# Gather holds on the Pool queue, interactions split per PSUM bank, and a reordered last tile across the tensor, scalar and vector engines

A Trainium2 kernel in raw Bass, reviewed for correctness before it was run.

## The reference

~~~python
import numpy as np
import jax
import jax.numpy as jnp
def _softmax(x, axis=-1):
    return jax.nn.softmax(x, axis=axis)
def _gelu(x):
    return jax.nn.gelu(x, approximate=True)
def _silu(x):
    return jax.nn.silu(x)
def _sigmoid(x):
    return jax.nn.sigmoid(x)
def _layernorm(x, axis=-1, eps=1e-05):
    m = jnp.mean(x, axis=axis, keepdims=True)
    v = jnp.var(x, axis=axis, keepdims=True)
    return (x - m) / jnp.sqrt(v + eps)
def _scatter_add(tgt, idx, src, axis=0):
    return tgt.at[idx].add(src)
def _segment_sum(src, seg, n):
    return jax.ops.segment_sum(src, seg, n)
kernel_name = 'mk_rec_standalone_d1_rec_r8_21c91a'
def setup_inputs(seed: int=0):
    np.random.seed(seed)
    _w = jnp.asarray
    def _rec_inputs():
        import jax
        import jax.numpy as jnp
        _rk = jax.random.key(seed)
        r_dense = -0.00338568 + 1.0005 * jax.random.normal(jax.random.fold_in(_rk, 1), (512, 13), jnp.float32)
        r_sparse_idx = jnp.stack([jax.random.randint(jax.random.fold_in(jax.random.fold_in(_rk, 2), 0), (512,), 2, 12500, jnp.int32), jax.random.randint(jax.random.fold_in(jax.random.fold_in(_rk, 2), 1), (512,), 1, 99999, jnp.int32), jax.random.randint(jax.random.fold_in(jax.random.fold_in(_rk, 2), 2), (512,), 0, 12500, jnp.int32), jax.random.randint(jax.random.fold_in(jax.random.fold_in(_rk, 2), 3), (512,), 5, 12500, jnp.int32), jax.random.randint(jax.random.fold_in(jax.random.fold_in(_rk, 2), 4), (512,), 20, 99993, jnp.int32), jax.random.randint(jax.random.fold_in(jax.random.fold_in(_rk, 2), 5), (512,), 0, 99993, jnp.int32), jax.random.randint(jax.random.fold_in(jax.random.fold_in(_rk, 2), 6), (512,), 2, 99999, jnp.int32), jax.random.randint(jax.random.fold_in(jax.random.fold_in(_rk, 2), 7), (512,), 2, 99995, jnp.int32), jax.random.randint(jax.random.fold_in(jax.random.fold_in(_rk, 2), 8), (512,), 0, 99999, jnp.int32), jax.random.randint(jax.random.fold_in(jax.random.fold_in(_rk, 2), 9), (512,), 2, 99986, jnp.int32), jax.random.randint(jax.random.fold_in(jax.random.fold_in(_rk, 2), 10), (512,), 4, 99999, jnp.int32), jax.random.randint(jax.random.fold_in(jax.random.fold_in(_rk, 2), 11), (512,), 15, 99999, jnp.int32), jax.random.randint(jax.random.fold_in(jax.random.fold_in(_rk, 2), 12), (512,), 0, 99989, jnp.int32), jax.random.randint(jax.random.fold_in(jax.random.fold_in(_rk, 2), 13), (512,), 5, 99990, jnp.int32), jax.random.randint(jax.random.fold_in(jax.random.fold_in(_rk, 2), 14), (512,), 2, 99996, jnp.int32), jax.random.randint(jax.random.fold_in(jax.random.fold_in(_rk, 2), 15), (512,), 3, 99994, jnp.int32), jax.random.randint(jax.random.fold_in(jax.random.fold_in(_rk, 2), 16), (512,), 0, 99998, jnp.int32), jax.random.randint(jax.random.fold_in(jax.random.fold_in(_rk, 2), 17), (512,), 13, 99998, jnp.int32), jax.random.randint(jax.random.fold_in(jax.random.fold_in(_rk, 2), 18), (512,), 10, 12498, jnp.int32), jax.random.randint(jax.random.fold_in(jax.random.fold_in(_rk, 2), 19), (512,), 0, 99999, jnp.int32), jax.random.randint(jax.random.fold_in(jax.random.fold_in(_rk, 2), 20), (512,), 0, 99995, jnp.int32), jax.random.randint(jax.random.fold_in(jax.random.fold_in(_rk, 2), 21), (512,), 1, 99998, jnp.int32), jax.random.randint(jax.random.fold_in(jax.random.fold_in(_rk, 2), 22), (512,), 1, 99997, jnp.int32), jax.random.randint(jax.random.fold_in(jax.random.fold_in(_rk, 2), 23), (512,), 2, 99989, jnp.int32), jax.random.randint(jax.random.fold_in(jax.random.fold_in(_rk, 2), 24), (512,), 6, 12500, jnp.int32), jax.random.randint(jax.random.fold_in(jax.random.fold_in(_rk, 2), 25), (512,), 2, 99995, jnp.int32)], axis=1)
        return (r_dense, r_sparse_idx)
    r_dense, r_sparse_idx = _rec_inputs()
    def _L0_rec_setup():
        import jax, jax.numpy as jnp
        import numpy as np
        B, NF, D, V, NDENSE = (2048, 26, 64, 12500, 13)
        key = jax.random.key(seed)
        ks = jax.random.split(key, 16)
        s = 0.05
        return {'dense': jax.random.normal(ks[0], (B, NDENSE), jnp.float32), 'sparse_idx': jax.random.randint(ks[1], (B, NF), 0, V), 'emb_tables': jax.random.normal(ks[2], (NF, V, D), jnp.float32) * s, 'dw1': jax.random.normal(ks[3], (NDENSE, D), jnp.float32) * s, 'db1': jnp.zeros((D,), jnp.float32), 'dw2': jax.random.normal(ks[4], (D, D), jnp.float32) * s, 'db2': jnp.zeros((D,), jnp.float32), 'ow1': jax.random.normal(ks[5], ((NF + 1) * D + NF * (NF + 1) // 2, 512), jnp.float32) * s, 'ob1': jnp.zeros((512,), jnp.float32), 'ow2': jax.random.normal(ks[6], (512, 256), jnp.float32) * s, 'ob2': jnp.zeros((256,), jnp.float32), 'ow3': jax.random.normal(ks[7], (256, 128), jnp.float32) * s, 'ob3': jnp.zeros((128,), jnp.float32), 'ow4': jax.random.normal(ks[8], (128, 1), jnp.float32) * s, 'ob4': jnp.zeros((1,), jnp.float32)}
    _L0_rec_all = _L0_rec_setup()
    _L0_rec_in = {k: v for k, v in _L0_rec_all.items() if k in ('emb_tables', 'dw1', 'db1', 'dw2', 'db2', 'ow1', 'ob1', 'ow2', 'ob2', 'ow3', 'ob3', 'ow4', 'ob4')}
    del _L0_rec_all
    return {'r_dense': r_dense, 'r_sparse_idx': r_sparse_idx, 'L0_rec_emb_tables': _L0_rec_in['emb_tables'], 'L0_rec_dw1': _L0_rec_in['dw1'], 'L0_rec_db1': _L0_rec_in['db1'], 'L0_rec_dw2': _L0_rec_in['dw2'], 'L0_rec_db2': _L0_rec_in['db2'], 'L0_rec_ow1': _L0_rec_in['ow1'], 'L0_rec_ob1': _L0_rec_in['ob1'], 'L0_rec_ow2': _L0_rec_in['ow2'], 'L0_rec_ob2': _L0_rec_in['ob2'], 'L0_rec_ow3': _L0_rec_in['ow3'], 'L0_rec_ob3': _L0_rec_in['ob3'], 'L0_rec_ow4': _L0_rec_in['ow4'], 'L0_rec_ob4': _L0_rec_in['ob4']}
def reference(r_dense, r_sparse_idx, L0_rec_emb_tables, L0_rec_dw1, L0_rec_db1, L0_rec_dw2, L0_rec_db2, L0_rec_ow1, L0_rec_ob1, L0_rec_ow2, L0_rec_ob2, L0_rec_ow3, L0_rec_ob3, L0_rec_ow4, L0_rec_ob4):
    import jax
    import jax.numpy as jnp
    def _L0_rec_ref(dense, sparse_idx, emb_tables, dw1, db1, dw2, db2, ow1, ob1, ow2, ob2, ow3, ob3, ow4, ob4):
        import jax, jax.numpy as jnp
        import numpy as np
        B, NF, D, V, NDENSE = (2048, 26, 64, 12500, 13)
        h = jax.nn.relu(dense @ dw1 + db1)
        dense_emb = jax.nn.relu(h @ dw2 + db2)
        f_ids = jnp.arange(emb_tables.shape[0])[None, :]
        sparse_emb = emb_tables[f_ids, sparse_idx]
        emb = jnp.concatenate([dense_emb[:, None, :], sparse_emb], axis=1)
        inter = jnp.einsum('bfd,bgd->bfg', emb, emb)
        iu0, iu1 = jnp.triu_indices(emb.shape[1], k=1)
        pairs = inter[:, iu0, iu1]
        z = jnp.concatenate([emb.reshape(emb.shape[0], -1), pairs], axis=1)
        z = jax.nn.relu(z @ ow1 + ob1)
        z = jax.nn.relu(z @ ow2 + ob2)
        z = jax.nn.relu(z @ ow3 + ob3)
        return z @ ow4 + ob4
    y = _L0_rec_ref(r_dense, r_sparse_idx, L0_rec_emb_tables, L0_rec_dw1, L0_rec_db1, L0_rec_dw2, L0_rec_db2, L0_rec_ow1, L0_rec_ob1, L0_rec_ow2, L0_rec_ob2, L0_rec_ow3, L0_rec_ob3, L0_rec_ow4, L0_rec_ob4)
    return y
_drawn_inputs = setup_inputs
def setup_inputs(seed=0):
    import zlib
    import numpy as np
    out = dict(_drawn_inputs(seed))
    spreads = {'L0_rec_db1': (0.0, 0.1),
     'L0_rec_db2': (0.0, 0.1),
     'L0_rec_ob1': (0.0, 0.1),
     'L0_rec_ob2': (0.0, 0.1),
     'L0_rec_ob3': (0.0, 0.1)}
    factors = {}
    for name, (base, spread) in spreads.items():
        noise = np.random.default_rng([zlib.crc32(name.encode()), seed]).standard_normal(out[name].shape)
        drawn = base * np.exp(spread * noise) if base else spread * noise
        out[name] = jnp.asarray(drawn.astype(out[name].dtype))
    for name, factor in factors.items():
        out[name] = (out[name] * factor).astype(out[name].dtype)
    return out
~~~

## The kernel before

This version passed the check below.

~~~python
from contextlib import ExitStack
import concourse.bass as bass
from concourse import mybir
B = 512
NF = 26
V = 12500
D = 64
ND = 13
NE = NF + 1
H1, H2, H3 = 512, 256, 128
P = 128
TILES = B // P
LAST = TILES - 1
FIELD_CHUNKS = NF // 2
QUAD = 32
GROUPS = [(0, 4), (4, 8), (8, 12), (12, 13)]
NG = len(GROUPS)
SLOTS = 7
QUAD_SLOTS = [6, 6, 7, 7]
PLACES = 4 * SLOTS
DENSE_PLACE = SLOTS - 1
IDLE_PLACE = 2 * SLOTS - 1
EVEN_PLACE = 2 * SLOTS
ODD_PLACES = [0, 1, 2, 3, 7, 8, 9, 10, 4, 5, 11, 12, 27]
ONES_ROW = PLACES
CHUNKS = FIELD_CHUNKS + SLOTS
W_GROUP = 4
W_GROUPS = CHUNKS // W_GROUP
BANK_FROM = [0, P // 2, P]
EARLY = LAST * P
PACE = 256
Z1_STEPS = [(0, 1), (1, 2), (2, 4)]
K1 = H1 // P
LAYER2_STEPS = [[(0, 0)], [(0, 1), (1, 0), (1, 1)], [(0, 2), (0, 3), (1, 2), (1, 3)]]
DENSE_X, DENSE_W1, DENSE_W2, DENSE_B1, DENSE_B2 = 0, B, B + D, B + 2 * D, B + 2 * D + 1
DENSE_COLS = B + 2 * D + 2
IDENT, OW2, OW3 = 0, P, P + 4 * H2
OW4 = OW3 + 2 * H3
OB2, OB3, OB4 = OW4 + 1, OW4 + 3, OW4 + 4
SMALL_COLS = OW4 + 5
F32 = mybir.dt.float32
I32 = mybir.dt.int32
ACT = mybir.ActivationFunctionType
ALU = mybir.AluOpType
def place(field):
    return EVEN_PLACE + field // 2 if field % 2 == 0 else ODD_PLACES[field // 2]
def build(nc, idx, tables, dense_pack, small_pack, w1, out):
    with ExitStack() as ctx:
        def sb(name, shape, dt=F32):
            return ctx.enter_context(nc.sbuf_tensor(name, shape, dt))
        def ps(name, shape):
            return ctx.enter_context(nc.psum_tensor(name, shape, F32))
        def sem(name):
            return ctx.enter_context(nc.semaphore(name))
        idx_raw = sb("idx_raw", [P, TILES, NF], I32)
        idx_wrap = sb("idx_wrap", [P, TILES, NF], I32)
        idx_pos = sb("idx_pos", [P, TILES, NF], I32)
        table_base = sb("table_base", [P, TILES, NF], I32)
        rows = sb("rows", [P, TILES, NF], I32)
        gathered = sb("gathered", [P, TILES, NF, D])
        pace = sb("pace", [P, TILES * NF, PACE], mybir.dt.uint8)
        dense_sb = sb("dense_sb", [D, DENSE_COLS])
        small = sb("small", [P, SMALL_COLS])
        dense_h = sb("dense_h", [D, B])
        dense_emb = sb("dense_emb", [D, B])
        w = sb("w", [P, CHUNKS, H1])
        emb = sb("emb", [P, B, PLACES])
        pairs = sb("pairs", [P, TILES, SLOTS, P])
        z1 = sb("z1", [P, TILES, H1])
        z1t = sb("z1t", [P, K1, B])
        z2t = sb("z2t", [P, H2 // P, B])
        z3t = sb("z3t", [P, B])
        y = sb("y", [1, B])
        ident = small[:, IDENT:IDENT + P]
        ow2 = small[:, OW2:OW2 + 4 * H2].rearrange("p (k n) -> p k n", k=4)
        ow3 = small[:, OW3:OW3 + 2 * H3].rearrange("p (k n) -> p k n", k=2)
        ow4 = small[:, OW4:OW4 + 1]
        turned = [ps(f"turned{i}", [P, 512]) for i in range(2)]
        inter = [ps(f"inter{i}", [P, 512]) for i in range(2)]
        acc = [ps(f"acc{t}", [P, H1]) for t in range(TILES)]
        dense_mm1, dense_mm2 = inter[0][0:D, :], inter[1][0:D, :]
        idx_in = sem("idx_in")
        later_idx_in = sem("later_idx_in")
        base_made = sem("base_made")
        idx_step = sem("idx_step")
        rows_ready = sem("rows_ready")
        rows_done = sem("rows_done")
        dense_in = sem("dense_in")
        small_in = sem("small_in")
        w_in = [sem(f"w_in{i}") for i in range(W_GROUPS)]
        dense_mm = sem("dense_mm")
        dense_act = sem("dense_act")
        ones_set = sem("ones_set")
        group_in = [[sem(f"group_in{t}_{g}") for g in range(NG)] for t in range(TILES)]
        group_turned = sem("group_turned")
        kept_act = sem("kept_act")
        kept_dve = sem("kept_dve")
        dense_placed = sem("dense_placed")
        inter_done = sem("inter_done")
        moved_act = sem("moved_act")
        moved_dve = sem("moved_dve")
        acc_done = sem("acc_done")
        z1_done = sem("z1_done")
        z1_turn = sem("z1_turn")
        z1t_done = sem("z1t_done")
        z2_mm = sem("z2_mm")
        z2_act = sem("z2_act")
        z2_dve = sem("z2_dve")
        z3_mm = sem("z3_mm")
        z3_act = sem("z3_act")
        y_mm = sem("y_mm")
        y_done = sem("y_done")
        y_out = sem("y_out")
        block = ctx.enter_context(nc.Block())
        def tile_of(t):
            return slice(t * P, (t + 1) * P)
        def evens(t, g):
            c0, c1 = GROUPS[g]
            return emb[:, tile_of(t), EVEN_PLACE + c0:EVEN_PLACE + c1].rearrange("p b c -> p c b")
        def odds(t, g):
            c0, c1 = GROUPS[g]
            if g == 2:
                return emb[0:D, tile_of(t), 0:2 * SLOTS].rearrange("p b (h s) -> p h s b", s=SLOTS)[:, :, 4:6, :]
            first = ODD_PLACES[c0]
            return emb[0:D, tile_of(t), first:first + c1 - c0].rearrange("p b c -> p c b")
        def turned_odds(g):
            c0, c1 = GROUPS[g]
            bank = turned[g % 2][D:P, 0:(c1 - c0) * P]
            if g == 2:
                return bank.rearrange("p (h s b) -> p h s b", h=2, s=2)
            return bank.rearrange("p (c b) -> p c b", b=P)
        def turned_all(g):
            c0, c1 = GROUPS[g]
            return turned[g % 2][:, 0:(c1 - c0) * P].rearrange("p (c b) -> p c b", b=P)
        def move(copy, t, k, quads):
            b0, b1 = BANK_FROM[k:k + 2]
            bank = inter[k]
            for j in quads:
                for q in range(4):
                    top = QUAD_SLOTS[q]
                    src = bank[QUAD * j:QUAD * j + PLACES, 0:(b1 - b0) // 4 * PLACES] \
                        .rearrange("p (n g) -> p n g", g=PLACES)[:, :, SLOTS * q:SLOTS * q + top]
                    dst = pairs[QUAD * q:QUAD * q + PLACES, t, 0:top, b0:b1] \
                        .rearrange("p s (n j) -> p n s j", j=4)[:, :, :, j]
                    last = copy(dst, src)
            return last
        def z1_bank(t, step):
            return (inter[0], inter[1], turned[0])[step] if t == LAST else acc[t]
        @block.sync
        def _(sp):
            sp.dma_start(idx_raw[:, 0:1, :], idx[:, 0:1, :]).then_inc(idx_in, 16)
            sp.dma_start(idx_raw[:, 1:TILES, :], idx[:, 1:TILES, :]).then_inc(later_idx_in, 16)
            for g in range(W_GROUPS):
                groups = slice(g * W_GROUP, (g + 1) * W_GROUP)
                sp.dma_start(w[:, groups, :], w1[:, groups, :]).then_inc(w_in[g], 16)
            sp.wait_ge(y_done, 2)
            sp.dma_start(out, y[:]).then_inc(y_out, 16)
            sp.wait_ge(y_out, 16)
        @block.gpsimd
        def _(pool):
            nc.gpsimd.iota(table_base[:], pattern=[[0, TILES], [V, NF]], base=0,
                           channel_multiplier=0).then_inc(base_made, 1)
            pool.wait_ge(rows_ready, 1)
            for t in range(TILES):
                if t == 1:
                    pool.wait_ge(rows_done, 1)
                for g, (c0, c1) in enumerate(GROUPS):
                    for s in range(2 * c0, 2 * c1):
                        pool.indirect_dma_start(
                            out=gathered[:, t, s, :], out_offset=None, in_=tables,
                            in_offset=bass.IndirectOffsetOnAxis(ap=rows[:, t, s:s + 1], axis=0),
                        ).then_inc(group_in[t][g], 16)
                        nc.gpsimd.memset(pace[:, t * NF + s, :], 0)
        @block.tensor
        def _(pe):
            pe.wait_ge(dense_in, 16)
            nc.tensor.matmul(dense_mm1, dense_sb[0:ND, DENSE_W1:DENSE_W1 + D],
                             dense_sb[0:ND, DENSE_X:DENSE_X + B], start=True, stop=True).then_inc(dense_mm, 1)
            pe.wait_ge(dense_act, 1)
            nc.tensor.matmul(dense_mm2, dense_sb[:, DENSE_W2:DENSE_W2 + D],
                             dense_h[:], start=True, stop=True).then_inc(dense_mm, 1)
            pe.wait_ge(small_in, 16)
            def turn(t, g):
                c0, c1 = GROUPS[g]
                pe.wait_ge(group_in[t][g], 2 * (c1 - c0) * 16)
                if g >= 2:
                    kept(t, g - 2)
                elif t:
                    kept(t - 1, g + 2)
                for c in range(c0, c1):
                    mm = nc.tensor.transpose(turned[g % 2][:, (c - c0) * P:(c - c0 + 1) * P],
                                             gathered[:, t, 2 * c:2 * c + 2, :].rearrange("p f d -> p (f d)"), ident)
                mm.then_inc(group_turned, 1)
            def kept(t, g):
                pe.wait_ge(kept_dve if g % 2 else kept_act, t * 2 + g // 2 + 1)
            def field_products(t, g):
                if t == 0:
                    pe.wait_ge(w_in[g], 16)
                kept(t, g)
                for c in range(*GROUPS[g]):
                    nc.tensor.matmul(acc[t][:], emb[:, tile_of(t), place(2 * c)], w[:, c, :],
                                     start=(c == 0), stop=False)
            def interactions(t, banks=(0, 1)):
                if t == 0:
                    pe.wait_ge(dense_placed, 1)
                kept(t, 2)
                kept(t, 3)
                if t:
                    moved(t - 1)
                for k in banks:
                    for b in range(BANK_FROM[k], BANK_FROM[k + 1]):
                        j, n = b % 4, (b - BANK_FROM[k]) // 4
                        mm = nc.tensor.matmul(inter[k][QUAD * j:QUAD * j + PLACES, n * PLACES:(n + 1) * PLACES],
                                              emb[0:D, t * P + b, :], emb[0:D, t * P + b, :], start=True, stop=True)
                    mm.then_inc(inter_done, 1)
            def moved(t):
                pe.wait_ge(moved_act, t + 1)
                pe.wait_ge(moved_dve, t + 1)
            def pair_product(t):
                if t == 0:
                    pe.wait_ge(w_in[W_GROUPS - 2], 16)
                    pe.wait_ge(w_in[W_GROUPS - 1], 16)
                moved(t)
                for s in range(SLOTS):
                    mm = nc.tensor.matmul(acc[t][:], pairs[:, t, s, :], w[:, FIELD_CHUNKS + s, :],
                                          start=False, stop=(s == SLOTS - 1))
                mm.then_inc(acc_done, 1)
            def z1_to_features(t, steps):
                for step, (k0, k1) in enumerate(steps):
                    pe.wait_ge(z1_done, t + step + 1)
                    bank = z1_bank(t, step)
                    for k in range(k0, k1):
                        mm = nc.tensor.transpose(bank[:, k * P:(k + 1) * P],
                                                 z1[:, t, k * P:(k + 1) * P], ident)
                    mm.then_inc(z1_turn, 1)
            def layer2(samples, done, steps, banks):
                n = samples.stop - samples.start
                for step, products in enumerate(steps):
                    pe.wait_ge(z1t_done, done + step + 1)
                    for m, k in products:
                        mm = nc.tensor.matmul(banks[m][:, 0:n], ow2[:, k, m * P:(m + 1) * P],
                                              z1t[:, k, samples], start=(k == 0), stop=(k == K1 - 1))
                        if k == K1 - 1:
                            mm.then_inc(z2_mm, 1)
            def layer3(samples, part, bank):
                n = samples.stop - samples.start
                pe.wait_ge(z2_act, part + 1)
                nc.tensor.matmul(bank[:, 0:n], ow3[:, 0, :], z2t[:, 0, samples], start=True, stop=False)
                pe.wait_ge(z2_dve, part + 1)
                nc.tensor.matmul(bank[:, 0:n], ow3[:, 1, :], z2t[:, 1, samples], start=False, stop=True) \
                  .then_inc(z3_mm, 1)
            def layer4(samples, part, bank):
                n = samples.stop - samples.start
                pe.wait_ge(z3_act, part + 1)
                nc.tensor.matmul(bank[0:1, 0:n], ow4, z3t[:, samples], start=True, stop=True).then_inc(y_mm, 1)
            early, late = slice(0, EARLY), slice(EARLY, B)
            at_once = [(0, K1)]
            for t in range(TILES):
                if t:
                    interactions(t - 1)
                turn(t, 0)
                field_products(t, 0)
                if t:
                    pair_product(t - 1)
                    z1_to_features(t - 1, at_once)
                turn(t, 1)
                if t == LAST:
                    layer2(early, LAST - 1, [[(m, k) for m in range(2) for k in range(K1)]], (acc[0], acc[1]))
                field_products(t, 1)
                if t == LAST:
                    layer3(early, 0, acc[2])
                turn(t, 2)
                if t == LAST:
                    layer4(early, 0, acc[0])
                if t < LAST:
                    field_products(t, 2)
                turn(t, 3)
                if t < LAST:
                    field_products(t, 3)
            interactions(LAST, (0,))
            field_products(LAST, 2)
            interactions(LAST, (1,))
            field_products(LAST, 3)
            pair_product(LAST)
            z1_to_features(LAST, Z1_STEPS)
            layer2(late, LAST, LAYER2_STEPS, (acc[1], acc[2]))
            layer3(late, 1, turned[1])
            layer4(late, 1, inter[0])
        @block.scalar
        def _(act):
            act.dma_start(dense_sb[:], dense_pack).then_inc(dense_in, 16)
            act.dma_start(small[:], small_pack).then_inc(small_in, 16)
            act.wait_ge(dense_in, 16)
            act.wait_ge(dense_mm, 1)
            nc.scalar.activation(dense_h[:], dense_mm1, ACT.Relu,
                                 bias=dense_sb[:, DENSE_B1:DENSE_B1 + 1]).then_inc(dense_act, 1)
            act.wait_ge(dense_mm, 2)
            nc.scalar.activation(dense_emb[:], dense_mm2, ACT.Relu,
                                 bias=dense_sb[:, DENSE_B2:DENSE_B2 + 1]).then_inc(dense_act, 1)
            act.wait_ge(small_in, 16)
            def keep(t, g):
                act.wait_ge(group_turned, t * NG + g + 1)
                nc.scalar.activation(evens(t, g), turned_all(g), ACT.Copy)
                nc.scalar.activation(odds(t, g), turned_odds(g), ACT.Copy).then_inc(kept_act, 1)
            def moves(t):
                for k in range(2):
                    act.wait_ge(inter_done, t * 2 + k + 1)
                    last = move(lambda dst, src: nc.scalar.activation(dst, src, ACT.Copy), t, k, (0, 1))
                last.then_inc(moved_act, 1)
            def z1_relu(t, steps):
                act.wait_ge(acc_done, t + 1)
                for k0, k1 in steps:
                    nc.scalar.activation(z1[:, t, k0 * P:k1 * P], acc[t][:, k0 * P:k1 * P], ACT.Relu).then_inc(z1_done, 1)
            def z2_relu(samples, part, bank):
                act.wait_ge(z2_mm, part * 2 + 1)
                nc.scalar.activation(z2t[:, 0, samples], bank[:, 0:samples.stop - samples.start], ACT.Relu,
                                     bias=small[:, OB2:OB2 + 1]).then_inc(z2_act, 1)
            def z3_relu(samples, part, bank):
                act.wait_ge(z3_mm, part + 1)
                nc.scalar.activation(z3t[:, samples], bank[:, 0:samples.stop - samples.start], ACT.Relu,
                                     bias=small[:, OB3:OB3 + 1]).then_inc(z3_act, 1)
            act.wait_ge(ones_set, 2)
            act.wait_ge(dense_act, 2)
            nc.scalar.activation(emb[0:D, :, DENSE_PLACE], dense_emb[:], ACT.Copy)
            nc.scalar.activation(pairs[0:D, :, SLOTS - 1, :], dense_emb[:].rearrange("p (t b) -> p t b", b=P),
                                 ACT.Copy).then_inc(dense_placed, 1)
            early, late = slice(0, EARLY), slice(EARLY, B)
            at_once = [(0, K1)]
            for t in range(TILES):
                keep(t, 0)
                if t:
                    moves(t - 1)
                    z1_relu(t - 1, at_once)
                if t == LAST:
                    z2_relu(early, 0, acc[0])
                    z3_relu(early, 0, acc[2])
                keep(t, 2)
            moves(LAST)
            z1_relu(LAST, Z1_STEPS)
            z2_relu(late, 1, acc[1])
            z3_relu(late, 1, turned[1])
        @block.vector
        def _(dve):
            dve.wait_ge(idx_in, 16)
            def row_numbers(n, tiles, done):
                nc.vector.tensor_scalar(idx_wrap[:, tiles, :], idx_raw[:, tiles, :], 0, V, ALU.is_lt, ALU.mult) \
                  .then_inc(idx_step, 1)
                dve.wait_ge(idx_step, n + 1)
                nc.vector.scalar_tensor_tensor(idx_pos[:, tiles, :], idx_raw[:, tiles, :], -V,
                                               idx_wrap[:, tiles, :], ALU.max, ALU.add).then_inc(idx_step, 1)
                dve.wait_ge(idx_step, n + 2)
                dve.wait_ge(base_made, 1)
                nc.vector.scalar_tensor_tensor(rows[:, tiles, :], idx_pos[:, tiles, :], V - 1,
                                               table_base[:, tiles, :], ALU.min, ALU.add).then_inc(done, 1)
            row_numbers(0, slice(0, 1), rows_ready)
            dve.wait_ge(later_idx_in, 16)
            row_numbers(2, slice(1, TILES), rows_done)
            nc.vector.memset(pairs[:], 1.0).then_inc(ones_set, 1)
            nc.vector.memset(emb[:, :, IDLE_PLACE], 0.0).then_inc(ones_set, 1)
            dve.wait_ge(small_in, 16)
            def keep(t, g):
                dve.wait_ge(group_turned, t * NG + g + 1)
                nc.vector.tensor_copy(evens(t, g), turned_all(g))
                nc.vector.tensor_copy(odds(t, g), turned_odds(g)).then_inc(kept_dve, 1)
            def moves(t):
                for k in range(2):
                    dve.wait_ge(inter_done, t * 2 + k + 1)
                    last = move(nc.vector.tensor_copy, t, k, (2, 3))
                last.then_inc(moved_dve, 1)
            def z1_features(t, steps):
                for step, (k0, k1) in enumerate(steps):
                    dve.wait_ge(z1_turn, t + step + 1)
                    nc.vector.tensor_copy(z1t[:, k0:k1, tile_of(t)],
                                          z1_bank(t, step)[:, k0 * P:k1 * P].rearrange("p (k b) -> p k b", b=P)) \
                      .then_inc(z1t_done, 1)
            def z2_relu(samples, part, bank):
                dve.wait_ge(z2_mm, part * 2 + 2)
                nc.vector.tensor_scalar(z2t[:, 1, samples], bank[:, 0:samples.stop - samples.start],
                                        small[:, OB2 + 1:OB2 + 2], 0.0, ALU.add, ALU.max).then_inc(z2_dve, 1)
            def outputs(samples, part, bank):
                dve.wait_ge(y_mm, part + 1)
                nc.vector.tensor_scalar(y[:, samples], bank[0:1, 0:samples.stop - samples.start],
                                        small[0:1, OB4:OB4 + 1], None, ALU.add).then_inc(y_done, 1)
            early, late = slice(0, EARLY), slice(EARLY, B)
            at_once = [(0, K1)]
            for t in range(TILES):
                if t:
                    moves(t - 1)
                    z1_features(t - 1, at_once)
                keep(t, 1)
                if t == LAST:
                    z2_relu(early, 0, acc[1])
                    outputs(early, 0, acc[0])
                keep(t, 3)
            moves(LAST)
            z1_features(LAST, Z1_STEPS)
            z2_relu(late, 1, acc[2])
            outputs(late, 1, inter[0])
def lay_out(inputs):
    import numpy as np
    def given(name):
        return np.asarray(inputs[name])
    ow1 = given("L0_rec_ow1")
    w1 = np.zeros((P, CHUNKS, H1), ow1.dtype)
    fields = ow1[D:NE * D].reshape(FIELD_CHUNKS, P, H1)
    w1[:, 0:FIELD_CHUNKS] = fields.transpose(1, 0, 2)
    places = [DENSE_PLACE, *(place(s) for s in range(NF))]
    for g in range(1, NE):
        q, slot = divmod(places[g], SLOTS)
        for f in range(g):
            pair = NE * D + f * NE - f * (f + 1) // 2 + g - f - 1
            w1[QUAD * q + places[f], FIELD_CHUNKS + slot] = ow1[pair]
    w1[0:D, CHUNKS - 1] = ow1[0:D]
    w1[ONES_ROW, FIELD_CHUNKS] = given("L0_rec_ob1")
    dense_pack = np.zeros((D, DENSE_COLS), ow1.dtype)
    dense_pack[0:ND, DENSE_X:DENSE_X + B] = given("r_dense").T
    dense_pack[0:ND, DENSE_W1:DENSE_W1 + D] = given("L0_rec_dw1")
    dense_pack[:, DENSE_W2:DENSE_W2 + D] = given("L0_rec_dw2")
    dense_pack[:, DENSE_B1] = given("L0_rec_db1")
    dense_pack[:, DENSE_B2] = given("L0_rec_db2")
    small = np.zeros((P, SMALL_COLS), ow1.dtype)
    small[:, IDENT:IDENT + P] = np.eye(P, dtype=ow1.dtype)
    small[:, OW2:OW2 + 4 * H2] = given("L0_rec_ow2").reshape(4, P, H2).transpose(1, 0, 2).reshape(P, -1)
    small[:, OW3:OW3 + 2 * H3] = given("L0_rec_ow3").reshape(2, P, H3).transpose(1, 0, 2).reshape(P, -1)
    small[:, OW4:OW4 + 1] = given("L0_rec_ow4")
    small[:, OB2:OB2 + 2] = given("L0_rec_ob2").reshape(2, P).T
    small[:, OB3] = given("L0_rec_ob3")
    small[0, OB4] = given("L0_rec_ob4")[0]
    idx = given("r_sparse_idx").reshape(TILES, P, NF).transpose(1, 0, 2)
    return {
        "idx": np.ascontiguousarray(idx),
        "tables": given("L0_rec_emb_tables").reshape(NF * V, D),
        "dense_pack": dense_pack,
        "small_pack": small,
        "w1": w1,
    }
def kernel(**inputs):
    import concourse.bacc as bacc
    from concourse.bass_utils import run_bass_kernel_spmd
    nc = bacc.Bacc("TRN2", target_bir_lowering=False, num_devices=1)
    arrays = lay_out(inputs)
    args = [nc.dram_tensor(name, a.shape, mybir.dt.from_np(a.dtype), kind="ExternalInput").ap()
            for name, a in arrays.items()]
    out = nc.dram_tensor("out", (1, B), F32, kind="ExternalOutput").ap()
    build(nc, *args, out)
    got = run_bass_kernel_spmd(nc, [arrays], core_ids=[0])
    return got.results[0]["out"].reshape(B, 1)
~~~

## The change

The change keeps row gathers and the many small interaction matmuls out of each other's way. Pool stops after gathers 7 and 10 of each later tile until one bank of interactions is done, and the tensor engine starts that bank only once Pool has stopped. Interactions and moves are issued one bank at a time, so other work fits between the banks. In the last tile the early layers run before the final transposes, the copies of the last one-chunk group are shared between ScalarE and VectorE, and group 2's field products are spread between the interaction banks.

~~~diff
--- before.py
+++ after.py
@@ -28,8 +28,9 @@
 W_GROUPS = CHUNKS // W_GROUP
 BANK_FROM = [0, P // 2, P]
 EARLY = LAST * P
 PACE = 256
+HOLDS = [7, 10]
 Z1_STEPS = [(0, 1), (1, 2), (2, 4)]
 K1 = H1 // P
 LAYER2_STEPS = [[(0, 0)], [(0, 1), (1, 0), (1, 1)], [(0, 2), (0, 3), (1, 2), (1, 3)]]
 DENSE_X, DENSE_W1, DENSE_W2, DENSE_B1, DENSE_B2 = 0, B, B + D, B + 2 * D, B + 2 * D + 1
@@ -91,8 +92,9 @@
         dense_mm = sem("dense_mm")
         dense_act = sem("dense_act")
         ones_set = sem("ones_set")
         group_in = [[sem(f"group_in{t}_{g}") for g in range(NG)] for t in range(TILES)]
+        gathers_held = sem("gathers_held")
         group_turned = sem("group_turned")
         kept_act = sem("kept_act")
         kept_dve = sem("kept_dve")
         dense_placed = sem("dense_placed")
@@ -169,9 +171,12 @@
                         pool.indirect_dma_start(
                             out=gathered[:, t, s, :], out_offset=None, in_=tables,
                             in_offset=bass.IndirectOffsetOnAxis(ap=rows[:, t, s:s + 1], axis=0),
                         ).then_inc(group_in[t][g], 16)
-                        nc.gpsimd.memset(pace[:, t * NF + s, :], 0)
+                        paced = nc.gpsimd.memset(pace[:, t * NF + s, :], 0)
+                        if t and s in HOLDS:
+                            paced.then_inc(gathers_held, 1)
+                            pool.wait_ge(inter_done, 2 * (t - 1) + HOLDS.index(s) + 1)
         @block.tensor
         def _(pe):
             pe.wait_ge(dense_in, 16)
             nc.tensor.matmul(dense_mm1, dense_sb[0:ND, DENSE_W1:DENSE_W1 + D],
@@ -192,28 +197,32 @@
                                              gathered[:, t, 2 * c:2 * c + 2, :].rearrange("p f d -> p (f d)"), ident)
                 mm.then_inc(group_turned, 1)
             def kept(t, g):
                 pe.wait_ge(kept_dve if g % 2 else kept_act, t * 2 + g // 2 + 1)
-            def field_products(t, g):
+                if t == LAST and g == NG - 1:
+                    pe.wait_ge(kept_act, t * 2 + 3)
+            def field_products(t, g, chunks=None):
                 if t == 0:
                     pe.wait_ge(w_in[g], 16)
                 kept(t, g)
-                for c in range(*GROUPS[g]):
+                for c in range(*(chunks or GROUPS[g])):
                     nc.tensor.matmul(acc[t][:], emb[:, tile_of(t), place(2 * c)], w[:, c, :],
                                      start=(c == 0), stop=False)
-            def interactions(t, banks=(0, 1)):
-                if t == 0:
-                    pe.wait_ge(dense_placed, 1)
-                kept(t, 2)
-                kept(t, 3)
-                if t:
-                    moved(t - 1)
-                for k in banks:
-                    for b in range(BANK_FROM[k], BANK_FROM[k + 1]):
-                        j, n = b % 4, (b - BANK_FROM[k]) // 4
-                        mm = nc.tensor.matmul(inter[k][QUAD * j:QUAD * j + PLACES, n * PLACES:(n + 1) * PLACES],
-                                              emb[0:D, t * P + b, :], emb[0:D, t * P + b, :], start=True, stop=True)
-                    mm.then_inc(inter_done, 1)
+            def interactions(t, k):
+                if k == 0:
+                    if t == 0:
+                        pe.wait_ge(dense_placed, 1)
+                    kept(t, 2)
+                    kept(t, 3)
+                    if t:
+                        moved(t - 1)
+                if t < LAST:
+                    pe.wait_ge(gathers_held, 2 * t + k + 1)
+                for b in range(BANK_FROM[k], BANK_FROM[k + 1]):
+                    j, n = b % 4, (b - BANK_FROM[k]) // 4
+                    mm = nc.tensor.matmul(inter[k][QUAD * j:QUAD * j + PLACES, n * PLACES:(n + 1) * PLACES],
+                                          emb[0:D, t * P + b, :], emb[0:D, t * P + b, :], start=True, stop=True)
+                mm.then_inc(inter_done, 1)
             def moved(t):
                 pe.wait_ge(moved_act, t + 1)
                 pe.wait_ge(moved_dve, t + 1)
             def pair_product(t):
@@ -256,31 +265,34 @@
             early, late = slice(0, EARLY), slice(EARLY, B)
             at_once = [(0, K1)]
             for t in range(TILES):
                 if t:
-                    interactions(t - 1)
+                    interactions(t - 1, 0)
                 turn(t, 0)
+                if t:
+                    interactions(t - 1, 1)
                 field_products(t, 0)
                 if t:
                     pair_product(t - 1)
                     z1_to_features(t - 1, at_once)
                 turn(t, 1)
-                if t == LAST:
-                    layer2(early, LAST - 1, [[(m, k) for m in range(2) for k in range(K1)]], (acc[0], acc[1]))
-                field_products(t, 1)
-                if t == LAST:
-                    layer3(early, 0, acc[2])
-                turn(t, 2)
-                if t == LAST:
-                    layer4(early, 0, acc[0])
                 if t < LAST:
+                    field_products(t, 1)
+                    turn(t, 2)
                     field_products(t, 2)
-                turn(t, 3)
-                if t < LAST:
+                    turn(t, 3)
                     field_products(t, 3)
-            interactions(LAST, (0,))
-            field_products(LAST, 2)
-            interactions(LAST, (1,))
+            layer2(early, LAST - 1, [[(m, k) for m in range(2) for k in range(K1)]], (acc[0], acc[1]))
+            field_products(LAST, 1)
+            layer3(early, 0, acc[2])
+            layer4(early, 0, acc[0])
+            turn(LAST, 2)
+            turn(LAST, 3)
+            c0, c1 = GROUPS[2]
+            interactions(LAST, 0)
+            field_products(LAST, 2, (c0, c0 + 2))
+            interactions(LAST, 1)
+            field_products(LAST, 2, (c0 + 2, c1))
             field_products(LAST, 3)
             pair_product(LAST)
             z1_to_features(LAST, Z1_STEPS)
             layer2(late, LAST, LAYER2_STEPS, (acc[1], acc[2]))
@@ -301,13 +313,13 @@
             def keep(t, g):
                 act.wait_ge(group_turned, t * NG + g + 1)
                 nc.scalar.activation(evens(t, g), turned_all(g), ACT.Copy)
                 nc.scalar.activation(odds(t, g), turned_odds(g), ACT.Copy).then_inc(kept_act, 1)
-            def moves(t):
-                for k in range(2):
-                    act.wait_ge(inter_done, t * 2 + k + 1)
-                    last = move(lambda dst, src: nc.scalar.activation(dst, src, ACT.Copy), t, k, (0, 1))
-                last.then_inc(moved_act, 1)
+            def moves(t, k):
+                act.wait_ge(inter_done, t * 2 + k + 1)
+                last = move(lambda dst, src: nc.scalar.activation(dst, src, ACT.Copy), t, k, (0, 1))
+                if k == 1:
+                    last.then_inc(moved_act, 1)
             def z1_relu(t, steps):
                 act.wait_ge(acc_done, t + 1)
                 for k0, k1 in steps:
                     nc.scalar.activation(z1[:, t, k0 * P:k1 * P], acc[t][:, k0 * P:k1 * P], ACT.Relu).then_inc(z1_done, 1)
@@ -326,17 +338,22 @@
                                  ACT.Copy).then_inc(dense_placed, 1)
             early, late = slice(0, EARLY), slice(EARLY, B)
             at_once = [(0, K1)]
             for t in range(TILES):
+                if t:
+                    moves(t - 1, 0)
                 keep(t, 0)
                 if t:
-                    moves(t - 1)
+                    moves(t - 1, 1)
                     z1_relu(t - 1, at_once)
                 if t == LAST:
                     z2_relu(early, 0, acc[0])
                     z3_relu(early, 0, acc[2])
                 keep(t, 2)
-            moves(LAST)
+            act.wait_ge(group_turned, TILES * NG)
+            nc.scalar.activation(odds(LAST, NG - 1), turned_odds(NG - 1), ACT.Copy).then_inc(kept_act, 1)
+            moves(LAST, 0)
+            moves(LAST, 1)
             z1_relu(LAST, Z1_STEPS)
             z2_relu(late, 1, acc[1])
             z3_relu(late, 1, turned[1])
         @block.vector
@@ -361,13 +378,13 @@
             def keep(t, g):
                 dve.wait_ge(group_turned, t * NG + g + 1)
                 nc.vector.tensor_copy(evens(t, g), turned_all(g))
                 nc.vector.tensor_copy(odds(t, g), turned_odds(g)).then_inc(kept_dve, 1)
-            def moves(t):
-                for k in range(2):
-                    dve.wait_ge(inter_done, t * 2 + k + 1)
-                    last = move(nc.vector.tensor_copy, t, k, (2, 3))
-                last.then_inc(moved_dve, 1)
+            def moves(t, k):
+                dve.wait_ge(inter_done, t * 2 + k + 1)
+                last = move(nc.vector.tensor_copy, t, k, (2, 3))
+                if k == 1:
+                    last.then_inc(moved_dve, 1)
             def z1_features(t, steps):
                 for step, (k0, k1) in enumerate(steps):
                     dve.wait_ge(z1_turn, t + step + 1)
                     nc.vector.tensor_copy(z1t[:, k0:k1, tile_of(t)],
@@ -384,16 +401,21 @@
             early, late = slice(0, EARLY), slice(EARLY, B)
             at_once = [(0, K1)]
             for t in range(TILES):
                 if t:
-                    moves(t - 1)
+                    moves(t - 1, 0)
+                    moves(t - 1, 1)
                     z1_features(t - 1, at_once)
                 keep(t, 1)
                 if t == LAST:
                     z2_relu(early, 0, acc[1])
                     outputs(early, 0, acc[0])
-                keep(t, 3)
-            moves(LAST)
+                if t < LAST:
+                    keep(t, 3)
+            dve.wait_ge(group_turned, TILES * NG)
+            nc.vector.tensor_copy(evens(LAST, NG - 1), turned_all(NG - 1)).then_inc(kept_dve, 1)
+            moves(LAST, 0)
+            moves(LAST, 1)
             z1_features(LAST, Z1_STEPS)
             z2_relu(late, 1, acc[2])
             outputs(late, 1, inter[0])
 def lay_out(inputs):
~~~

## The check

The check is the build for the chip, then a run in the instruction-level simulator with its race detector on. The run must end, and the outputs must be finite and agree with the reference within bounds. The ways it can end:

A. it passes
B. a data race: two accesses to the same memory (SBUF, PSUM or DRAM) that nothing orders, a PSUM bank conflict among them
C. a semaphore race: a wait that different increments can meet, or an increment or clear that is not ordered with a wait and can change what the wait sees
D. deadlock or hang: instructions wait on each other for ever, whether the build finds the cycle, the simulator stops, or the run times out
E. NaN or inf turns up in an output or on the way
F. wrong values: finite, but they differ from the reference by more than the check allows
G. a read of memory that was never written or still holds another tile's data, or an access out of bounds
H. the build refuses the kernel: no space, an operand or instruction that the hardware rules do not allow, or a check of the builder such as low-precision accumulation
I. the chip stops the program with an error

## The review, before the run

**Pool and PE handshake.** For t = 1..3 Pool raises `gathers_held` at s = 7 and s = 10, giving 1..6 in all. It then waits for `inter_done` at `2 * (t - 1) + HOLDS.index(s) + 1`, also 1..6.
- PE waits for `gathers_held >= 2 * t + k + 1` only when `t < LAST`, so it asks for 1..6 in the same order.
- Each Pool wait is released by the bank that its own increment allowed, so there is no cycle.
- `turn(t, 0)` needs s = 0..7, all issued before the first hold. `turn(t, 1)` needs s up to 15, after both releases.

**Deadlock over the new order.** For t = 1:
- PE runs `interactions(0, 0)`, `turn(1, 0)`, `interactions(0, 1)`, `field_products(1, 0)`.
- ACT runs `moves(0, 0)`, `keep(1, 0)`, `moves(0, 1)`, `z1_relu`. DVE runs both moves, then `z1_features`, then `keep(1, 1)`.
- Every wait points to work earlier in another queue.

In the last tile `layer4(early)` precedes `turn(LAST, 2)`. ACT reaches `z3_relu` before `keep(3, 2)`, and DVE reaches `outputs(early)` before its wait for `TILES * NG`. This is safe.

**Counts.** `kept_act` reaches 8 after `keep(3, 2)` and 9 after the extra odds copy. `kept(LAST, 3)` asks for `kept_dve >= 8` and `kept_act >= 9`. `moved_act` and `moved_dve` still rise once per tile, after bank 1. Each semaphore has one incrementing engine, except the per-group DMA semaphores, whose waits ask for the full total.

**Bank reuse.**
- `interactions(t, 1)` relies on the `moved(t - 1)` wait made for bank 0, and PE program order carries it.
- `turned[0]` is reused for z1 after `kept_act >= 8`. `turned[1]` is reused by late layer 3 after both last-group copies.
- `acc[0]`, `acc[1]` and `acc[2]` are guarded by `z1t_done`, `z2_act`, `z2_dve` and `z3_act` as before.

**Values and shapes.** The split of group 2 into (8, 10) and (10, 12) covers each chunk once, and `start` is still true only at c = 0. The last group's evens go to place 26 and its odds to place 27, which are disjoint elements of `emb`. No new read of unwritten memory appears.

**PSUM access by two engines.** `move` gives ACT j = 0, 1 and DVE j = 2, 3 of one bank, so concurrent reads of `inter[k]` stay in different 32-partition quadrants. The other PSUM readers in the old version are on separate banks or ordered by semaphores.

**Least trusted place: the last group's copy.**
- ACT waits `group_turned >= 16`, then runs `odds(LAST, NG - 1), turned_odds(NG - 1)`. This reads `turned[1][64:128, 0:128]`.
- DVE waits for the same value, then runs `evens(LAST, NG - 1), turned_all(NG - 1)`. This reads `turned[1][0:128, 0:128]`.
- Both engines read the same 2 KiB bank in quadrants 2 and 3, and no semaphore orders one read against the other. `kept_act` and `kept_dve` only make PE wait for both.
- The code makes them concurrent by design. Before the change DVE made both copies itself, one after the other.

The Trainium skill, "PSUM — Partial Sum Buffer", says that two engines on one bank and quadrant at once collide, ScalarE reads against VectorE reads included, and that colliding reads mostly return wrong data. No byte has a write hazard here, so an ordinary read/write race detector would stay silent. A detector that tracks bank and quadrant across engines would report the pair. The old kernel does not settle which kind this is, because it contains no such pair. No line of the code closes this suspicion.

Chances: A 44, B 48, C 1, D 2, E 1, F 1, G 1, H 1, I 1.

Forecast: B.

## The result

The version failed with a data race.

~~~text
PsumBankConflict: PSUM bank conflict (core 0): Activation READ(turned1) and the earlier DVE READ(turned1) both use PSUM bank 1, partitions 64-95, and nothing orders them: the earlier instruction is DVE instruction #76 and engine Activation is only synchronized with DVE instructions through #74. Two engines may not access one 2048-byte PSUM bank within the same 32-partition quadrant at the same time, reads included and whether or not their bytes overlap (here partitions 0-127 on DVE and 64-127 on Activation): the bank is one single-ported RAM per partition and the hardware does not arbitrate. On trn2 the NEFF runs to completion and NRT reports TRAINIUM_NC_ERROR_TYPE_PSUM_COLLISION (NRT_EXEC_COMPLETED_WITH_ERR, code 1004), a colliding read can return corrupted data and a colliding Activation or DVE write is mostly dropped; measured for every pairing of a PE write, an Activation read or write and a DVE read or write in one block, clean across quadrants and across banks. Order the two with a semaphore wait, or put them on different banks. (neuron-cc's scheduler fences such pairs, in a pass concourse does not run; Tile serializes the accesses to each PSUM bank.)
Prior Instruction I-1513 : DVE TensorCopy wait:S[group_turned]>=16 out=[dt.float32@emb_set+10778:[[14336, 128], [28, 128]]] in=[dt.float32@turned1_set:[[512, 128], [1, 128]]]  update:S[kept_dve]++1
Current Instruction I-1381 : ACT Activation wait:S[group_turned]>=16 out=[dt.float32@emb_set+10779:[[14336, 64], [28, 128]]] in=[dt.float32@turned1_set+32768:[[512, 64], [1, 128]], 0, 1, 0] func=ActivationFunctionType.Copy  update:S[kept_act]++1
~~~

## The repair

A later version passed the same check. Against the failing version:

~~~diff
--- before.py
+++ after.py
@@ -195,6 +195,10 @@
                 for c in range(c0, c1):
                     mm = nc.tensor.transpose(turned[g % 2][:, (c - c0) * P:(c - c0 + 1) * P],
                                              gathered[:, t, 2 * c:2 * c + 2, :].rearrange("p f d -> p (f d)"), ident)
+                if t == LAST and g == NG - 1:
+                    moved(t - 1)
+                    mm = nc.tensor.transpose(inter[0][:, 0:P],
+                                             gathered[:, t, 2 * c0:2 * c0 + 2, :].rearrange("p f d -> p (f d)"), ident)
                 mm.then_inc(group_turned, 1)
             def kept(t, g):
                 pe.wait_ge(kept_dve if g % 2 else kept_act, t * 2 + g // 2 + 1)
@@ -350,7 +354,8 @@
                     z3_relu(early, 0, acc[2])
                 keep(t, 2)
             act.wait_ge(group_turned, TILES * NG)
-            nc.scalar.activation(odds(LAST, NG - 1), turned_odds(NG - 1), ACT.Copy).then_inc(kept_act, 1)
+            nc.scalar.activation(odds(LAST, NG - 1), inter[0][D:P, 0:P].rearrange("p (c b) -> p c b", b=P), ACT.Copy) \
+              .then_inc(kept_act, 1)
             moves(LAST, 0)
             moves(LAST, 1)
             z1_relu(LAST, Z1_STEPS)
~~~

## Which parts matter

Each of these was run through the same check:

- only the part of the repair at lines 198 to 198 (from `mm.then_inc(group_turned, 1)`) of the failing version: failed with a data race, as before
- only the part of the repair at lines 353 to 353 (from `nc.scalar.activation(odds(LAST, NG - 1), turned_odds(NG - 1), ACT.Copy`) of the failing version: read memory that it had not written, or went out of bounds ("RuntimeError: Attempt to read data for psum tensor inter0 (id: 3) accessed memory that's partially uninitialized")

## Why

**The lines at fault.** The change takes the last tile's one-chunk group away from DVE's `keep(t, 3)` and shares its two copies between two engines.
- ACT runs `act.wait_ge(group_turned, TILES * NG)` and then copies `turned_odds(NG - 1)`.
- DVE runs `dve.wait_ge(group_turned, TILES * NG)` and then copies `turned_all(NG - 1)`.

`TILES * NG` is 4 * 4 = 16, so the same PE increment releases both.

**What they touch.** For g = 3, `turned[g % 2]` is `turned[1]`.
- `turned_odds(3)` reads `turned[1][D:P, 0:P]`, which is partitions 64-127.
- `turned_all(3)` reads partitions 0-127 of the same columns.

A `[P, 512]` fp32 PSUM tensor fills one 2 KiB bank. The two reads therefore share a bank in quadrants 2 and 3. The message names partitions 64-95, the first shared quadrant.

**Why nothing orders them.** Neither engine waits for the other's copy. `kept_act` and `kept_dve` are raised when the copies finish, and only PE waits on them, in `kept(LAST, 3)`.

The instruction numbers in the message fit a count of DVE instructions, with waits left out.
- `row_numbers` gives 6 and the memsets give 2.
- The t = 0 trip gives 4, which makes 12.
- The t = 1 and t = 2 trips give 21 each: 16 moves, 1 z1 copy and 4 keep copies. That makes 54.
- The t = 3 trip gives 16 + 1 + 2, which makes 73.
- `z2_relu(early, 0, acc[1])` is then #74, `outputs(early, 0, acc[0])` is #75 and the evens copy is #76.

PE waits for #74 through `z2_dve` in `layer3(early, 0, acc[2])`. PE then raises `group_turned` to 16. That is why ACT is synchronized with DVE "through #74" and not with #76.

In the version before, DVE made both copies one after the other and ACT never read `turned[1]` in that phase.

**The repair.** PE transposes the same gathered chunk a second time into `inter[0][:, 0:P]`. ACT takes its odds from `inter[0][D:P, 0:P]`, while DVE still reads `turned[1]`. The two copies now read different banks and may run together. This is a cure: the shared bank access is gone.

The increment of `group_turned` now sits on the second transpose. The total stays 16, and because PE matmuls complete in program order it covers both transposes.

**Which parts count.** Both halves are needed.
- With the extra transpose alone, ACT still reads `turned[1]`, and the run failed with a data race as before.
- With the new ACT source alone, the run stopped with "Attempt to read data for psum tensor inter0 (id: 3) accessed memory that's partially uninitialized". By then `inter[0]` held only `dense_mm1` in partitions 0-63 and interaction blocks of `PLACES` = 28 partitions in each 32. Partitions 92-95 and 124-127 had never been written.

The added `moved(t - 1)` keeps the transpose from overwriting `inter[0]` before `moves(2, 0)` has read it. `pair_product(LAST - 1)` already made PE wait for the same values earlier in its queue, so the line looks redundant. Leaving it out was not run. The later overwrite of `inter[0]` by `interactions(LAST, 0)` is held back by `kept(LAST, 3)`, which waits for `kept_act` at 9.

The `HOLDS` handshake, the split of interactions and moves by bank, the moved `layer3` and `layer4` calls and the split of group 2 are unrelated. They remain in the version that passed.

**Not settled.** An ACT wait on `kept_dve` at 8 before its copy, or both copies given back to DVE with the PE wait for `kept_act` at 9 taken out, should also remove the pair. Neither was run.

## On a chip

It can do harm on trn2 when the two copies overlap in time: the run can end with status 1004, and a colliding read can return corrupted data, which here goes into `emb` and on into the output. This rests on the tool message and on the Trainium skill page "PSUM — Partial Sum Buffer", which reports ScalarE reads against VectorE reads on one bank and quadrant as measured collisions. How often the copies would overlap in this kernel on a chip is not shown.

## The review in hindsight

The review named the fault and forecast the right case. The deciding step was "Both engines read the same 2 KiB bank in quadrants 2 and 3, and no semaphore orders one read against the other." It got there by writing out both slices and both waits.

Its weak point is the near-even split, A 44 against B 48. That rested on "No byte has a write hazard here, so an ordinary read/write race detector would stay silent", which leaves open whether the detector follows banks, although case B of the check names a PSUM bank conflict. The bank rule itself the review stated correctly.

The code gave a further hint. `moves` gives ACT quads `(0, 1)` and DVE quads `(2, 3)` of one bank, so the kernel already kept concurrent readers in separate quadrants. The review noted this split as safe but did not use it as evidence that the new pair breaks the pattern.

## What to carry to other kernels

When work on one PSUM tile is shared between ScalarE and VectorE, compare the two accesses by bank and 32-partition quadrant; two reads count as a conflict. Two engines released by the same semaphore value are not ordered with each other by that release, and a third engine that waits for both afterwards does not order them either. Cure such a pair by putting the operands in separate banks or separate quadrants, or by making one engine wait for a semaphore that the other's access raises on completion. When a read is redirected to another bank, check that every element it covers has been written first, and that earlier readers of that bank are done before it is overwritten.
